# Four-layer graph network over 128 graphs, four graphs per step

A Trainium2 kernel in raw Bass, and a series of changes to it. Each change is traced through the code, then its result is given.

Each step handles a group of four graphs and overlaps three stages: layer 0 attention of group t, layer 1 of group t - 1, and layers 2 and 3 of group t - 2. The tensor, scalar and vector engines walk the same 14 slots per step, and the program order of each inside a slot is fixed by its `step` function. PSUM holds the q and k projections, the layer 0 scores and the layer 3 probability transposes in `S`, the other layer 0 transposes and projections in `T`, attention output in `O`, layer 1 in `M` and the rest of layers 2 and 3 in `L`; most SBUF intermediates of a head are double-buffered by `h % 2`. All cross-engine order comes from semaphores that count upward over the whole run, eight per group for layer 0 heads and four per group for layer 3 heads.

## The inputs

The reference program's inputs, by name, type and shape:

~~~text
x: float32 [128, 128, 128]
adj: float32 [128, 128, 128]
L0_gnn_W_q: float32 [128, 128]
L0_gnn_W_k: float32 [128, 128]
L0_gnn_W_v: float32 [128, 128]
L0_gnn_W_e: float32 [8, 1]
L0_gnn_W_o: float32 [128, 128]
L1_gnn_w_se: float32 [3, 128]
L1_gnn_b_se: float32 [3]
L1_gnn_conv1_w: float32 [128, 128, 1]
L1_gnn_bn1_g: float32 [128]
L1_gnn_bn1_b: float32 [128]
L1_gnn_bn1_m: float32 [128]
L1_gnn_bn1_v: float32 [128]
L1_gnn_conv2_w: float32 [128, 128, 17]
L1_gnn_bn2_g: float32 [128]
L1_gnn_bn2_b: float32 [128]
L1_gnn_bn2_m: float32 [128]
L1_gnn_bn2_v: float32 [128]
L1_gnn_w_msg: float32 [128, 128]
L1_gnn_b_msg: float32 [128]
L1_gnn_w_ih: float32 [384, 256]
L1_gnn_b_ih: float32 [384]
L1_gnn_w_hh: float32 [384, 128]
L1_gnn_b_hh: float32 [384]
L2_gnn_W_w: float32 [128, 128]
L2_gnn_W_b: float32 [128]
L2_gnn_a_w: float32 [256]
L2_gnn_a_b: float32 [1]
L3_gnn_W: float32 [128, 128]
L3_gnn_a: float32 [4, 64]
~~~

## The kernel

This version passes the check below. Parts that the changes do not touch are left out, as marked.

~~~python
from contextlib import ExitStack
import concourse.bass as bass
from concourse import mybir
F32 = mybir.dt.float32
BF16 = mybir.dt.bfloat16
ALU = mybir.AluOpType
ACT = mybir.ActivationFunctionType
AX = mybir.AxisListType.X
N = 128
GB = 4
W = GB * N
GROUPS = N // GB
H0, D0 = 8, 16
H3, D3 = 4, 32
TAPS, PAD = 17, 8
NP = N + 2 * PAD
EPS = 1e-5
NEG0 = -1.0e30
NEG3 = -9.0e15
SLOPE = 0.2
NS = 3
KS = 3 * NS
HC = N + 2
GC = N + H3
DMA = 16
(C_G1, C_B1, C_M1, C_V1, C_G2, C_B2, C_M2, C_V2, C_BIR, C_BIZ, C_BIN, C_BHR, C_BHZ, C_BHN, C_A1, C_A2,
 C_WB) = range(17)
NCOL = 17
R_WE, R_BM, R_WB, R_AB = 0, H0, H0 + N, H0 + 2 * N
NROW = H0 + 2 * N + 1
WQ, WK, WV, WO, W1, WM, WL2, WL2N, WL3, WL3T, WHH = (N * i for i in range(11))
WIC, WIN, WC2 = N * 13, N * 16, N * 19
NMAT = N * (19 + TAPS)
def build(nc, x_n, x_t, adj_n, adj_t, mats, wse, cols, rows, bse, att3, out):
    with ExitStack() as ctx:
        def sb(name, shape, dt=F32):
            return ctx.enter_context(nc.sbuf_tensor(name, shape, dt))
        def ps(name, shape, dt=F32):
            return ctx.enter_context(nc.psum_tensor(name, shape, dt))
        def sem(name):
            return ctx.enter_context(nc.semaphore(name))
# ... lines 42 to 49 left out
        ones = sb("ones", [128, 128])
        headm = sb("headm", [128, H0])
        sel = sb("sel", [KS, 4])
        sel2 = sb("sel2", [KS, 1])
# ... lines 54 to 58 left out
        gb = sb("gb", [128, 2])
        rowb = sb("rowb", [128, H0 + 2 * N + 2])
        brow = sb("brow", [1, 2])
        l2w = sb("l2w", [128, HC])
        l3w = sb("l3w", [128, GC])
        wa2 = sb("wa2", [128, H3])
        wa2b = sb("wa2b", [128, H3, 128])
        we = rowb[:, 0:H0]
        bmsg = rowb[:, H0:H0 + N]
        bl2 = rowb[:, H0 + N:H0 + 2 * N + 2]
        xn = [sb(f"xn{p}", [128, W]) for p in range(2)]
        xt = [sb(f"xt{p}", [128, W]) for p in range(2)]
# ... lines 71 to 75 left out
        kT = sb("kT", [128, W])
        kh = sb("kh", [128, H0, W])
        vpad = sb("vpad", [128, GB * H0 * 32])
        sc0 = sb("sc0", [128, 2, W])
        nm0 = sb("nm0", [128, 2, GB])
# ... lines 81 to 84 left out
        pT0 = sb("pT0", [128, 2, W])
        oT = sb("oT", [128, W])
        r0 = sb("r0", [128, W])
        x1 = sb("x1", [128, W])
# ... lines 89 to 129 left out
        rec3 = sb("rec3", [128, 2, GB])
        p3 = sb("p3", [128, 2, W])
        pT3 = sb("pT3", [128, 2, W])
        o3T = sb("o3T", [128, W])
        r3 = sb("r3", [128, W])
# ... lines 135 to 139 left out
        S = [ps("S0", [128, W]), ps("S1", [128, W])]
        T = ps("T", [128, W])
        O = ps("O", [128, W])
        M = ps("M", [128, 2, W])
        L = ps("L", [128, 2, W])
        names = """wload wcol ones_set pads_set sel_set id_set const_set bn1_ bn2_ bn3_ bn4_ rows_ps rowb_set
            brow_ps brow_set bl2_ps bl2_set wa_ps wa_set wa2b_set prep
            q_ps k_ps v_ps qT_ready kT_ready v_ready mask0_ready mask3_ready oT_ready wo_ps res0_done
            x1t_ps x1T_ready c1_ps hp_ready d_ps dd_ready sq_ready lr_done msg_ps m1_done msg_ready c2_ps
            u_done xc_ready arg_ps em_ready aT_done nmp_ps nmT_ready ghn_ps r_ps tr_ready z_ps tz_ready
            gin_ps rr_done g1_done g2_done n_ready dx_done zd_done y_done yt_ps
            x2t_ps x2T_ready h2_ps hb_done eg_ready hg_done num_ps dn_done rdn_done wr_done r2_done
            x3t_ps x3T_ready h3_ps h3_ready o3T_ready o3n_ps r3_done""".split()
        per_head = """kh_ready qk_ps sc_ready nm_ready exp_done rec_done p_ready tr_ps pT_ready pv_ps
            e3_ps z3_ready l3_done nm3_ready exp3_done rec3_done p3_ready tr3_ps pT3_ready pv3_ps""".split()
        q = {n: sem(n) for n in names + per_head}
        loaded = [sem("loaded0"), sem("loaded1")]
# ... lines 157 to 163 left out
        def g(t, b):
            return t[:, b * N:(b + 1) * N]
        def per(t):
            return t.rearrange("p (b n) -> p b n", b=GB)
        def wide(s):
            return s.unsqueeze(2).broadcast_to([128, GB, N])
        def wait(eng, s, value):
            if isinstance(value, int) and value <= 0:
                return
            eng.wait_ge(s, value)
        def steps(eng, step):
            step(0, 0, True, False, False)
            step(0, 1, True, True, False)
            step(1, 0, True, True, True)
            step(1, 1, True, True, True)
            with eng.Fori(2, GROUPS // 2) as k:
                step(k, 0, True, True, True)
                step(k, 1, True, True, True)
            step(GROUPS // 2, 0, False, True, True)
            step(GROUPS // 2, 1, False, False, True)
        block = ctx.enter_context(nc.Block())
        @block.sync
        def _(sp):
# ... lines 187 to 194 left out
            def load_next(t, p):
                sp.wait_ge(q["v_ps"], t + 1)
                sp.wait_ge(q["res0_done"], t + 1)
                sp.wait_ge(q["mask3_ready"], t + 1)
                load(t + 2, p)
            def store(t, p):
# ... lines 201 to 233 left out
        def _(pool):
# ... lines 235 to 246 left out
            pool.affine_select(out=headm[:, :], in_=headm[:, :], compare_op=ALU.is_ge, fill=0.0, base=0,
                               pattern=[[-D0, H0]], channel_multiplier=1).then_inc(q["id_set"], 1)
            pool.affine_select(out=sel[:, :], in_=sel[:, :], compare_op=ALU.is_ge, fill=0.0, base=0,
                               pattern=[[-NS, 4]], channel_multiplier=1).then_inc(q["id_set"], 1)
            pool.wait_ge(q["id_set"], 3)
            pool.affine_select(out=headm[:, :], in_=headm[:, :], compare_op=ALU.is_ge, fill=0.0, base=D0 - 1,
                               pattern=[[D0, H0]], channel_multiplier=-1).then_inc(q["const_set"], 1)
            pool.affine_select(out=sel[:, :], in_=sel[:, :], compare_op=ALU.is_ge, fill=0.0, base=NS - 1,
                               pattern=[[NS, 4]], channel_multiplier=-1).then_inc(q["const_set"], 1)
# ... lines 256 to 272 left out
            def k_heads(s):
                wait(pool, q["wo_ps"], s)
                pool.wait_ge(q["kT_ready"], s + 1)
                pool.tensor_tensor(kh[:, 0, :], kT[:, :], headm[:, 0:1].broadcast_to([128, W]), ALU.mult)\
                    .then_inc(q["kh_ready"], 1)
                for h in range(1, H0):
                    pool.tensor_scalar(kh[:, h, :], kT[:, :], headm[:, h:h + 1], 1.0, ALU.mult, ALU.mult)\
                        .then_inc(q["kh_ready"], 1)
            def step(k, p, l0, l1, l23):
                t = 2 * k + p
                m, u = t - 1, t - 2
                if l0:
                    k_heads(t)
                if l23:
                    rsqrt(2, u)
                if l1:
                    pool.wait_ge(loaded_t[1 - p], (k + p) * DMA)
                    pool.wait_ge(q["em_ready"], m + 1)
                    wait(pool, q["nmp_ps"], m)
                    pool.tensor_tensor(aT[:, :], em[:, :], at[1 - p][:, :], ALU.mult).then_inc(q["aT_done"], 1)
                if l1:
                    pool.wait_ge(q["n_ready"], m + 1)
                    wait(pool, q["y_done"], m)
                    pool.tensor_tensor(dx[:, :], x1T[:, :], nT[:, :], ALU.subtract)
                    pool.tensor_tensor(nx[:, :], x1T[:, :], nT[:, :], ALU.add).then_inc(q["dx_done"], 1)
                if l0:
                    rsqrt(0, t)
                if l1:
                    rsqrt(1, m)
                if l23:
                    rsqrt(3, u)
            steps(pool, step)
        @block.tensor
        def _(pe):
# ... lines 307 to 319 left out
            def transpose4(dst, src):
                for b in range(GB):
                    last = nc.tensor.transpose(g(dst, b), g(src, b), ident[:, :])
                return last
            def project(s, p, k):
                pe.wait_ge(loaded[p], (k + 1) * 3 * DMA)
                wait(pe, q["sc_ready"], 8 * s)
                mm(S[0][:, :], wm[:, WQ:WQ + N], xt[p][:, :], start=True, stop=True).then_inc(q["q_ps"], 1)
                mm(S[1][:, :], wm[:, WK:WK + N], xt[p][:, :], start=True, stop=True).then_inc(q["k_ps"], 1)
                wait(pe, q["res0_done"], s)
                for b in range(GB):
                    last = mm(g(T, b), g(xt[p], b), wm[:, WV:WV + N], start=True, stop=True)
                last.then_inc(q["v_ps"], 1)
            def scores(s, h):
                if h == 0:
                    pe.wait_ge(q["mask0_ready"], s + 1)
                    pe.wait_ge(q["qT_ready"], s + 1)
                pe.wait_ge(q["kh_ready"], 8 * s + h + 1)
                wait(pe, q["sc_ready"], 8 * s + h - 1)
                mm(S[h % 2][:, :], identb[:, :], mask0[:, :], start=True, stop=False, skip_group_check=True)
                for b in range(GB):
                    last = mm(g(S[h % 2], b), g(qT, b), g(kh[:, h, :], b), start=False, stop=True,
                              skip_group_check=True)
                last.then_inc(q["qk_ps"], 1)
            def probs_T(s, h):
                pe.wait_ge(q["p_ready"], 8 * s + h + 1)
                wait(pe, q["pT_ready"], 8 * s + h)
                if h == 0:
                    pe.wait_ge(q["v_ready"], s + 1)
                transpose4(T, p0[:, h % 2, :]).then_inc(q["tr_ps"], 1)
            def values(s, h):
                pe.wait_ge(q["pT_ready"], 8 * s + h + 1)
                if h == 0:
                    wait(pe, q["oT_ready"], s)
                r = slice(32 * (h // 2), 32 * (h // 2) + 32)
                for b in range(GB):
                    c = (b * H0 + h) * 32
                    last = mm(O[r, b * N:(b + 1) * N], vpad[:, c:c + 32], g(pT0[:, h % 2, :], b),
                              start=(h % 2 == 0 and b == 0), stop=(h % 2 == 1), skip_group_check=True)
                last.then_inc(q["pv_ps"], 1)
            def project_out(s):
                pe.wait_ge(q["oT_ready"], s + 1)
                for b in range(GB):
                    last = mm(g(T, b), g(oT, b), wm[:, WO:WO + N], start=True, stop=True)
                last.then_inc(q["wo_ps"], 1)
            def conv_taps(m, a, z):
                if a == 0:
                    pe.wait_ge(q["hp_ready"], m + 1)
                for t in range(a, z):
                    last = mm(per(M[:, 1, :]), wm[:, WC2 + t * N:WC2 + (t + 1) * N], hp[:, :, t:t + N],
                              start=(t == 0), stop=(t == TAPS - 1), skip_group_check=True)
                if z == TAPS:
                    last.then_inc(q["c2_ps"], 1)
            def gate(bank, j, parts, done):
# ... lines 374 to 377 left out
            def layer1(m, i):
                if i == 0:
                    pe.wait_ge(ln_out[0], m + 1)
                    wait(pe, q["g2_done"], m)
                    transpose4(M[:, 0, :], x1).then_inc(q["x1t_ps"], 1)
                if i == 1:
                    pe.wait_ge(q["x1T_ready"], m + 1)
                    wait(pe, ln_out[1], m)
                    mm(M[:, 1, :], wm[:, W1:W1 + N], x1T[:, :], start=True, stop=True).then_inc(q["c1_ps"], 1)
                    mm(M[0:KS, 0, :], wse_s[:, :], x1T[:, :], start=True, stop=True).then_inc(q["d_ps"], 1)
                if i == 2:
                    pe.wait_ge(q["dd_ready"], m + 1)
                    for b in range(GB):
                        last = mm(g(M[:, 0, :], b), g(x1T, b), wm[:, WM:WM + N], start=True, stop=True)
                    last.then_inc(q["msg_ps"], 1)
                if i == 3:
                    pe.wait_ge(q["lr_done"], m + 1)
                    pe.wait_ge(q["m1_done"], m + 1)
                    for b in range(GB):
                        last = mm(g(M[:, 0, :], b), g(ll, b), g(lr, b), start=True, stop=True)
                    last.then_inc(q["arg_ps"], 1)
                if 2 <= i < 2 + len(TAP_CUTS) - 1:
                    conv_taps(m, TAP_CUTS[i - 2], TAP_CUTS[i - 1])
                if i == 6:
                    pe.wait_ge(q["aT_done"], m + 1)
                    pe.wait_ge(q["msg_ready"], m + 1)
                    for b in range(GB):
                        last = mm(g(M[:, 0, :], b), g(msg, b), g(aT, b), start=True, stop=True)
                    last.then_inc(q["nmp_ps"], 1)
                if i == 8:
                    pe.wait_ge(q["nmT_ready"], m + 1)
                    pe.wait_ge(q["xc_ready"], m + 1)
                    gate(1, 0, [(WHH, x1T), (WIC, xcT), (WIN, nmT)], "r_ps")
                    gate(0, 1, [(WHH, x1T), (WIC, xcT), (WIN, nmT)], "z_ps")
                if i == 9:
                    pe.wait_ge(q["tr_ready"], m + 1)
                    gate(1, 2, [(WHH, x1T)], "ghn_ps")
                    pe.wait_ge(q["tz_ready"], m + 1)
                    gate(0, 2, [(WIC, xcT), (WIN, nmT)], "gin_ps")
                if i == 12:
                    pe.wait_ge(q["y_done"], m + 1)
                    transpose4(M[:, 1, :], yT).then_inc(q["yt_ps"], 1)
            def layers23(t, i, p, l0):
                u = t - 2
                if i == 0:
                    pe.wait_ge(ln_out[1], u + 1)
                    wait(pe, q["r3_done"], u)
                    transpose4(L[:, 0, :], x2).then_inc(q["x2t_ps"], 1)
                if i == 1:
                    pe.wait_ge(q["x2T_ready"], u + 1)
                    for b in range(GB):
                        c = (b % 2) * HC
                        last = mm(L[:, b // 2, c:c + HC], g(x2T, b), l2w[:, :], start=True, stop=True)
                    last.then_inc(q["h2_ps"], 1)
                if i == 3:
                    pe.wait_ge(q["hg_done"], u + 1)
                    for b in range(GB):
                        c = (b % 2) * HC
                        last = mm(L[:, b // 2, c:c + HC], g(at[p], b), hg[:, b, :], start=True, stop=True)
                    last.then_inc(q["num_ps"], 1)
                if i == 5:
                    pe.wait_ge(ln_out[2], u + 1)
                    transpose4(L[:, 0, :], x3).then_inc(q["x3t_ps"], 1)
                if i == 6:
                    pe.wait_ge(q["x3T_ready"], u + 1)
                    for b in range(GB):
                        c = (b % 2) * GC
                        last = mm(L[:, b // 2, c:c + GC], g(x3T, b), l3w[:, :], start=True, stop=True)
                    last.then_inc(q["h3_ps"], 1)
                if 9 <= i < 9 + H3:
                    h = i - 9
                    pe.wait_ge(q["p3_ready"], H3 * u + h + 1)
                    if l0 and h == 0:
                        pe.wait_ge(q["sc_ready"], H0 * t + H0)
                    if h >= 2:
                        pe.wait_ge(q["pT3_ready"], H3 * u + h - 1)
                    transpose4(S[h % 2], p3[:, h % 2, :]).then_inc(q["tr3_ps"], 1)
                if 7 <= i < 7 + H3:
                    h = i - 7
                    if h == 0:
                        pe.wait_ge(q["h3_ready"], u + 1)
                        pe.wait_ge(q["mask3_ready"], u + 1)
                    else:
                        pe.wait_ge(q["z3_ready"], H3 * u + h)
                    mm(L[:, 0, :], wa2b[:, h, :], x3T[:, :], start=True, stop=False)
                    mm(L[:, 0, :], identb[:, :], mask3[p][:, :], start=False, stop=True)\
                        .then_inc(q["e3_ps"], 1)
                if 9 <= i < 9 + H3:
                    h = i - 9
                    pe.wait_ge(q["pT3_ready"], H3 * u + h + 1)
                    for b in range(GB):
                        last = mm(L[32 * h:32 * h + 32, 1, b * N:(b + 1) * N], h3[:, b, h * D3:(h + 1) * D3],
                                  g(pT3[:, h % 2, :], b), start=(b == 0), stop=True, skip_group_check=True)
                    last.then_inc(q["pv3_ps"], 1)
            def layer3_out(u):
                pe.wait_ge(q["o3T_ready"], u + 1)
                pe.wait_ge(q["z3_ready"], H3 * u + H3)
                transpose4(L[:, 0, :], o3T).then_inc(q["o3n_ps"], 1)
            def step(k, p, l0, l1, l23):
                t = 2 * k + p
                for i in range(SLOTS):
                    if l0:
                        if i == 0:
                            project(t, p, k)
                        if 0 <= i - 1 < H0:
                            scores(t, i - 1)
                        if 0 <= i - 3 < H0:
                            probs_T(t, i - 3)
                    if l1:
                        layer1(t - 1, i)
                    if l23:
                        layers23(t, i, p, l0)
                    if l0:
                        if 0 <= i - 3 < H0:
                            values(t, i - 3)
                        if i == H0 + 3:
                            project_out(t)
                    if l23 and i == SLOTS - 1:
                        layer3_out(t - 2)
            steps(pe, step)
        @block.scalar
        def _(act):
            fn = nc.scalar.activation
            def project(s, p, k):
                act.wait_ge(q["q_ps"], s + 1)
                wait(act, q["qk_ps"], 8 * s)
                fn(qT[:, :], S[0][:, :], ACT.Copy, scale=float(D0) ** -0.5).then_inc(q["qT_ready"], 1)
                act.wait_ge(q["k_ps"], s + 1)
                wait(act, q["kh_ready"], 8 * s)
                fn(kT[:, :], S[1][:, :], ACT.Copy).then_inc(q["kT_ready"], 1)
                act.wait_ge(q["v_ps"], s + 1)
                wait(act, q["pv_ps"], 8 * s)
                src = T[:, :].rearrange("p (m e d) -> p m e d", e=2, d=D0)
                dst = vpad[:, :].rearrange("p (m e f d) -> p m e f d", e=2, f=2, d=D0)
                fn(dst[:, :, 0, 0, :], src[:, :, 0, :], ACT.Copy)
                fn(dst[:, :, 1, 1, :], src[:, :, 1, :], ACT.Copy).then_inc(q["v_ready"], 1)
            def exps(s, h):
                act.wait_ge(q["nm_ready"], 8 * s + h + 1)
                wait(act, q["p_ready"], 8 * s + h - 1)
                for b in range(GB):
                    last = fn(g(e0[:, h % 2, :], b), g(sc0[:, h % 2, :], b), ACT.Exp, bias=nm0[:, h % 2, b:b + 1],
                              accum_out=sum0[:, h % 2, b:b + 1])
                last.then_inc(q["exp_done"], 1)
            def probs_T(s, h):
                act.wait_ge(q["tr_ps"], 8 * s + h + 1)
                wait(act, q["pv_ps"], 8 * s + h - 1)
                fn(pT0[:, h % 2, :], T[:, :], ACT.Copy).then_inc(q["pT_ready"], 1)
            def layer1(m, i):
                if i == 0:
                    act.wait_ge(q["x1t_ps"], m + 1)
                    wait(act, q["y_done"], m)
                    fn(x1T[:, :], M[:, 0, :], ACT.Copy).then_inc(q["x1T_ready"], 1)
                if i == 1:
                    act.wait_ge(q["c1_ps"], m + 1)
                    wait(act, q["c2_ps"], m)
                    fn(hp[:, :, PAD:PAD + N], per(M[:, 1, :]), ACT.Relu, bias=bnb[:, 0:1], scale=bns[:, 0:1])\
                        .then_inc(q["hp_ready"], 1)
                    act.wait_ge(q["d_ps"], m + 1)
                    wait(act, q["lr_done"], m)
                    fn(dd[:, :], M[0:KS, 0, :], ACT.Identity, bias=bse_s[:, :]).then_inc(q["dd_ready"], 1)
                if i == 2:
                    act.wait_ge(q["dd_ready"], m + 1)
                    fn(sql[:, :], dd[:, :], ACT.Square, scale=sel[:, 2:3], bias=sel[:, 1:2])
                    fn(sqr[:, :], dd[:, :], ACT.Square, scale=sel[:, 1:2], bias=sel[:, 2:3])\
                        .then_inc(q["sq_ready"], 1)
                    act.wait_ge(q["m1_done"], m + 1)
                    wait(act, q["nmp_ps"], m)
                    fn(msg[:, :], m1[:, :], ACT.Relu).then_inc(q["msg_ready"], 1)
                if i == 3:
                    act.wait_ge(q["arg_ps"], m + 1)
                    wait(act, q["aT_done"], m)
                    fn(em[:, :], M[:, 0, :], ACT.Exp).then_inc(q["em_ready"], 1)
                if i == 7:
                    act.wait_ge(q["nmp_ps"], m + 1)
                    wait(act, q["gin_ps"], m)
                    fn(nmT[:, :], M[:, 0, :], ACT.Copy).then_inc(q["nmT_ready"], 1)
                    act.wait_ge(q["u_done"], m + 1)
                    fn(xcT[:, :], u1[:, :], ACT.Relu, bias=bnb[:, 1:2]).then_inc(q["xc_ready"], 1)
                if i == 8:
                    act.wait_ge(q["r_ps"], m + 1)
                    wait(act, q["rr_done"], m)
                    fn(tr[:, :], M[:, 1, :], ACT.Tanh, bias=gb[:, 0:1], scale=0.5).then_inc(q["tr_ready"], 1)
                    act.wait_ge(q["z_ps"], m + 1)
                    wait(act, q["zd_done"], m)
                    fn(tz[:, :], M[:, 0, :], ACT.Tanh, bias=gb[:, 1:2], scale=0.5).then_inc(q["tz_ready"], 1)
                if i == 10:
                    act.wait_ge(q["g2_done"], m + 1)
                    wait(act, q["dx_done"], m)
                    fn(nT[:, :], g2[:, :], ACT.Tanh, bias=col[:, C_BIN:C_BIN + 1]).then_inc(q["n_ready"], 1)
            def layers23(u, i):
                if i == 0:
                    act.wait_ge(q["x2t_ps"], u + 1)
                    wait(act, q["h2_ps"], u)
                    fn(x2T[:, :], L[:, 0, :], ACT.Copy).then_inc(q["x2T_ready"], 1)
                if i == 1:
                    act.wait_ge(q["hb_done"], u + 1)
                    wait(act, q["wr_done"], u)
                    fn(eg[:, :, :], h2[:, :, N:HC], ACT.Exp).then_inc(q["eg_ready"], 1)
                if i == 5:
                    act.wait_ge(q["x3t_ps"], u + 1)
                    wait(act, q["e3_ps"], H3 * u)
                    fn(x3T[:, :], L[:, 0, :], ACT.Copy).then_inc(q["x3T_ready"], 1)
                if i == 6:
                    act.wait_ge(q["h3_ps"], u + 1)
                    wait(act, q["pv3_ps"], H3 * u)
                    fn(h3[:, :, :].rearrange("p (a b) c -> p a (b c)", a=2), L[:, 0:2, 0:2 * GC], ACT.Copy)\
                        .then_inc(q["h3_ready"], 1)
                if 9 <= i < 9 + H3:
                    h = i - 9
                    act.wait_ge(q["tr3_ps"], H3 * u + h + 1)
                    wait(act, q["pv3_ps"], H3 * u + h - 1)
                    fn(pT3[:, h % 2, :], S[h % 2][:, :], ACT.Copy).then_inc(q["pT3_ready"], 1)
                if 7 <= i < 7 + H3:
                    h = i - 7
                    if h == 0:
                        act.wait_ge(q["h3_ready"], u + 1)
                    act.wait_ge(q["e3_ps"], H3 * u + h + 1)
                    wait(act, q["l3_done"], H3 * u + h - 1)
                    for b in range(GB):
                        last = fn(g(z3[:, h % 2, :], b), g(L[:, 0, :], b), ACT.Identity,
                                  bias=h3[:, b, N + h:N + h + 1])
                    last.then_inc(q["z3_ready"], 1)
                if 8 <= i < 8 + H3:
                    h = i - 8
                    act.wait_ge(q["nm3_ready"], H3 * u + h + 1)
                    wait(act, q["p3_ready"], H3 * u + h - 1)
                    for b in range(GB):
                        last = fn(g(e3[:, h % 2, :], b), g(l3[:, h % 2, :], b), ACT.Exp,
                                  bias=nm3[:, h % 2, b:b + 1], accum_out=sum3[:, h % 2, b:b + 1])
                    last.then_inc(q["exp3_done"], 1)
            act.wait_ge(q["prep"], 1)
            def step(k, p, l0, l1, l23):
                t = 2 * k + p
                for i in range(SLOTS):
                    if l0:
                        if i == 0:
                            project(t, p, k)
                        if 0 <= i - 2 < H0:
                            exps(t, i - 2)
                        if 0 <= i - 3 < H0:
                            probs_T(t, i - 3)
                        if i == H0 + 3:
                            act.wait_ge(q["pv_ps"], 8 * t + 8)
                            wait(act, q["wo_ps"], t)
                            fn(oT[:, :], O[:, :], ACT.Copy).then_inc(q["oT_ready"], 1)
                    if l1:
                        layer1(t - 1, i)
                    if l23:
                        layers23(t - 2, i)
                    if l23 and i == SLOTS - 1:
                        u = t - 2
                        act.wait_ge(q["pv3_ps"], H3 * u + H3)
                        wait(act, q["o3n_ps"], u)
                        fn(o3T[:, :], L[:, 1, :], ACT.Copy).then_inc(q["o3T_ready"], 1)
            steps(act, step)
        @block.vector
        def _(dve):
            v = nc.vector
            dve.wait_ge(q["bn2_"], 1)
            v.tensor_tensor(bns[:, 0:1], bns[:, 0:1], col[:, C_G1:C_G1 + 1], ALU.mult)
            v.tensor_tensor(bns[:, 1:2], bns[:, 1:2], col[:, C_G2:C_G2 + 1], ALU.mult).then_inc(q["bn3_"], 1)
            dve.wait_ge(q["bn3_"], 1)
            v.tensor_tensor(bnt[:, 0:1], bns[:, 0:1], col[:, C_M1:C_M1 + 1], ALU.mult)
            v.tensor_tensor(bnt[:, 1:2], bns[:, 1:2], col[:, C_M2:C_M2 + 1], ALU.mult).then_inc(q["bn3_"], 1)
            v.tensor_tensor(gb[:, :], col[:, C_BIR:C_BIZ + 1], col[:, C_BHR:C_BHZ + 1], ALU.add)\
                .then_inc(q["bn4_"], 1)
            dve.wait_ge(q["bn3_"], 2)
# ... lines 645 to 648 left out
            dve.wait_ge(q["rows_ps"], 1)
            v.tensor_copy(rowb[:, 0:H0 + 2 * N], M[:, 0, 0:H0 + 2 * N])
            dve.wait_ge(q["brow_ps"], 1)
            v.tensor_copy(brow[:, :], M[0:1, 1, 0:2]).then_inc(q["bn4_"], 1)
# ... lines 653 to 664 left out
            dve.wait_ge(q["const_set"], 4)
            v.tensor_copy(rowb[:, H0 + 2 * N:H0 + 2 * N + 2], S[1][:, 0:2]).then_inc(q["prep"], 1)
            dve.wait_ge(q["prep"], 1)
            def layer_norm(i, u, src):
# ... lines 669 to 676 left out
            def layer_norm_end(i, u, src, dst):
                dve.wait_ge(ln_rstd[i], u + 1)
                dve.wait_ge(ln_aggr[i], u + 1)
                for b in range(GB):
                    last = v.tensor_scalar(g(dst, b), g(src, b), meanv[i][:, b, 0:1], rstd[i][:, b:b + 1],
                                           ALU.subtract, ALU.mult)
                last.then_inc(ln_out[i], 1)
# ... lines 684 to 688 left out
            def masks3(s, p):
                wait(dve, q["e3_ps"], H3 * (s - 1))
                v.tensor_scalar(mask3[p][:, :], an[p][:, :], 0.0, NEG3, ALU.is_le, ALU.mult)\
                    .then_inc(q["mask3_ready"], 1)
            def scores(s, h, p):
                dve.wait_ge(q["qk_ps"], 8 * s + h + 1)
                wait(dve, q["exp_done"], 8 * s + h - 1)
                v.scalar_tensor_tensor(out=sc0[:, h % 2, :], in0=an[p][:, :], scalar=we[:, h:h + 1],
                                       in1=S[h % 2][:, :], op0=ALU.mult, op1=ALU.add).then_inc(q["sc_ready"], 1)
                dve.wait_ge(q["sc_ready"], 8 * s + h + 1)
                v.tensor_reduce(nm0[:, h % 2, :], per(sc0[:, h % 2, :]), AX, ALU.max, negate=True)\
                    .then_inc(q["nm_ready"], 1)
# ... lines 701 to 707 left out
            def front_end(s, p):
                dve.wait_ge(q["wo_ps"], s + 1)
                wait(dve, ln_out[0], s)
                v.tensor_tensor(r0[:, :], T[:, :], xn[p][:, :], ALU.add).then_inc(q["res0_done"], 1)
                dve.wait_ge(q["res0_done"], s + 1)
                layer_norm(0, s, r0)
            def layer1(m, i):
                if i == 2:
                    dve.wait_ge(q["msg_ps"], m + 1)
                    wait(dve, q["msg_ready"], m)
                    v.tensor_tensor(per(m1[:, :]), per(M[:, 0, :]),
                                    bmsg.unsqueeze(1).broadcast_to([128, GB, N]), ALU.add)\
                        .then_inc(q["m1_done"], 1)
                    dve.wait_ge(q["sq_ready"], m + 1)
                    dve.wait_ge(q["dd_ready"], m + 1)
                    wait(dve, q["arg_ps"], m)
                    v.scalar_tensor_tensor(out=lr[:, :], in0=dd[:, :], scalar=sel[:, 0:1], in1=sqr[:, :],
                                           op0=ALU.mult, op1=ALU.subtract)
                    v.scalar_tensor_tensor(out=ll[:, :], in0=dd[:, :], scalar=sel2[:, 0:1], in1=sql[:, :],
                                           op0=ALU.mult, op1=ALU.add).then_inc(q["lr_done"], 1)
                if i == 7:
                    dve.wait_ge(q["c2_ps"], m + 1)
                    dve.wait_ge(q["x1T_ready"], m + 1)
                    wait(dve, q["xc_ready"], m)
                    v.scalar_tensor_tensor(out=u1[:, :], in0=M[:, 1, :], scalar=bns[:, 1:2], in1=x1T[:, :],
                                           op0=ALU.mult, op1=ALU.add).then_inc(q["u_done"], 1)
                if i == 9:
                    dve.wait_ge(q["tr_ready"], m + 1)
                    v.tensor_scalar(rr[:, :], tr[:, :], 0.5, 0.5, ALU.mult, ALU.add).then_inc(q["rr_done"], 1)
                if i == 10:
                    dve.wait_ge(q["rr_done"], m + 1)
                    dve.wait_ge(q["ghn_ps"], m + 1)
                    v.scalar_tensor_tensor(out=g1[:, :], in0=M[:, 1, :], scalar=col[:, C_BHN:C_BHN + 1],
                                           in1=rr[:, :], op0=ALU.add, op1=ALU.mult).then_inc(q["g1_done"], 1)
                    dve.wait_ge(q["g1_done"], m + 1)
                    dve.wait_ge(q["gin_ps"], m + 1)
                    wait(dve, q["n_ready"], m)
                    v.tensor_tensor(g2[:, :], M[:, 0, :], g1[:, :], ALU.add).then_inc(q["g2_done"], 1)
                if i == 11:
                    dve.wait_ge(q["dx_done"], m + 1)
                    dve.wait_ge(q["tz_ready"], m + 1)
                    v.scalar_tensor_tensor(out=zd[:, :], in0=tz[:, :], scalar=1.0, in1=dx[:, :],
                                           op0=ALU.add, op1=ALU.mult).then_inc(q["zd_done"], 1)
                    dve.wait_ge(q["zd_done"], m + 1)
                    wait(dve, q["yt_ps"], m)
                    v.scalar_tensor_tensor(out=yT[:, :], in0=zd[:, :], scalar=0.5, in1=nx[:, :],
                                           op0=ALU.mult, op1=ALU.add).then_inc(q["y_done"], 1)
                if i == 12:
                    dve.wait_ge(q["yt_ps"], m + 1)
                    layer_norm(1, m, M[:, 1, :])
                if i == 13:
                    wait(dve, q["x2t_ps"], m)
                    wait(dve, q["r2_done"], m)
                    layer_norm_end(1, m, M[:, 1, :], x2)
            def layers23(u, i):
                if i == 1:
                    dve.wait_ge(q["h2_ps"], u + 1)
                    wait(dve, q["hg_done"], u)
                    for a in range(2):
                        last = v.tensor_tensor(h2[:, 2 * a:2 * a + 2, :],
                                               L[:, a, 0:2 * HC].rearrange("p (b c) -> p b c", c=HC),
                                               bl2.unsqueeze(1).broadcast_to([128, 2, HC]), ALU.add)
                    last.then_inc(q["hb_done"], 1)
                if i == 2:
                    dve.wait_ge(q["hb_done"], u + 1)
                    dve.wait_ge(q["eg_ready"], u + 1)
                    wait(dve, q["num_ps"], u)
                    v.tensor_tensor(hg[:, :, 0:N], h2[:, :, 0:N], wide(eg[:, :, 1]), ALU.mult)
                    v.tensor_copy(hg[:, :, N:HC], eg[:, :, 1:2].broadcast_to([128, GB, 2])).then_inc(q["hg_done"], 1)
                if i == 3:
                    num = L[:, 0:2, 0:2 * HC].rearrange("p a (b c) -> p a b c", c=HC)
                    dve.wait_ge(q["num_ps"], u + 1)
                    v.tensor_tensor(dn[:, :].rearrange("p (a b) -> p a b", a=2), num[:, :, :, N],
                                    eg[:, :, 0].rearrange("p (a b) -> p a b", a=2), ALU.mult)\
                        .then_inc(q["dn_done"], 1)
                    dve.wait_ge(q["dn_done"], u + 1)
                    v.reciprocal(rdn[:, :], dn[:, :]).then_inc(q["rdn_done"], 1)
                    dve.wait_ge(q["rdn_done"], u + 1)
                    v.tensor_tensor(wr[:, :], rdn[:, :], eg[:, :, 0], ALU.mult).then_inc(q["wr_done"], 1)
                    dve.wait_ge(q["wr_done"], u + 1)
                    dve.wait_ge(ln_out[1], u + 1)
                    wait(dve, ln_out[2], u)
                    for b in range(GB):
                        last = v.scalar_tensor_tensor(out=g(r2, b), in0=num[:, b // 2, b % 2, 0:N],
                                                      scalar=wr[:, b:b + 1], in1=g(x2, b),
                                                      op0=ALU.mult, op1=ALU.add)
                    last.then_inc(q["r2_done"], 1)
                    dve.wait_ge(q["r2_done"], u + 1)
                    layer_norm(2, u, r2)
                if i == 4:
                    wait(dve, q["x3t_ps"], u)
                    wait(dve, q["r3_done"], u)
                    layer_norm_end(2, u, r2, x3)
                if 8 <= i < 8 + H3:
                    h = i - 8
                    dve.wait_ge(q["exp3_done"], H3 * u + h + 1)
                    v.reciprocal(rec3[:, h % 2, :], sum3[:, h % 2, :]).then_inc(q["rec3_done"], 1)
                    dve.wait_ge(q["rec3_done"], H3 * u + h + 1)
                    wait(dve, q["tr3_ps"], H3 * u + h - 1)
                    v.tensor_tensor(per(p3[:, h % 2, :]), per(e3[:, h % 2, :]), wide(rec3[:, h % 2, :]),
                                    ALU.mult).then_inc(q["p3_ready"], 1)
                if 7 <= i < 7 + H3:
                    h = i - 7
                    dve.wait_ge(q["z3_ready"], H3 * u + h + 1)
                    wait(dve, q["exp3_done"], H3 * u + h - 1)
                    v.scalar_tensor_tensor(out=l3[:, h % 2, :], in0=z3[:, h % 2, :], scalar=SLOPE,
                                           in1=z3[:, h % 2, :], op0=ALU.mult, op1=ALU.max)\
                        .then_inc(q["l3_done"], 1)
                    dve.wait_ge(q["l3_done"], H3 * u + h + 1)
                    v.tensor_reduce(nm3[:, h % 2, :], per(l3[:, h % 2, :]), AX, ALU.max, negate=True)\
                        .then_inc(q["nm3_ready"], 1)
            def step(k, p, l0, l1, l23):
                t = 2 * k + p
                for i in range(SLOTS):
                    if l0:
                        if i == 0:
                            masks(t, p, k)
                        if 0 <= i - 1 < H0:
                            scores(t, i - 1, p)
                        if 0 <= i - 2 < H0:
                            norm(t, i - 2)
                    if l1:
                        layer1(t - 1, i)
                    if l23:
                        layers23(t - 2, i)
                    if l0:
                        if i == H0 + 3:
                            front_end(t, p)
                        if i == H0 + 4:
                            wait(dve, q["x1t_ps"], t)
                            layer_norm_end(0, t, r0, x1)
                            masks3(t, p)
                    if l23 and i == SLOTS - 1:
                        u = t - 2
                        dve.wait_ge(q["o3n_ps"], u + 1)
                        dve.wait_ge(ln_out[2], u + 1)
                        wait(dve, ln_out[3], u)
                        v.tensor_tensor(r3[:, :], L[:, 0, :], x3[:, :], ALU.add).then_inc(q["r3_done"], 1)
                        dve.wait_ge(q["r3_done"], u + 1)
                        layer_norm(3, u, r3)
                        wait(dve, stored[p], (k - 1) * DMA)
                        layer_norm_end(3, u, r3, xo[p])
            steps(dve, step)
TAP_CUTS = (0, 3, 6, 10, 14, TAPS)
SLOTS = 14
def kernel(**inputs):
    import numpy as np
    import concourse.bacc as bacc
    from concourse.bass_utils import run_bass_kernel_spmd
    i = {n: np.ascontiguousarray(a) for n, a in inputs.items()}
    flat = lambda a: np.ascontiguousarray(a.reshape(N, -1))
    wih = i["L1_gnn_w_ih"].T
    mats = np.concatenate(
        [i["L0_gnn_W_q"].T, i["L0_gnn_W_k"].T, i["L0_gnn_W_v"].T, i["L0_gnn_W_o"].T,
         i["L1_gnn_conv1_w"][:, :, 0].T, i["L1_gnn_w_msg"].T, i["L2_gnn_W_w"].T, i["L2_gnn_W_w"],
         i["L3_gnn_W"], i["L3_gnn_W"].T, i["L1_gnn_w_hh"].T, wih[0:N], wih[N:2 * N],
         i["L1_gnn_conv2_w"].transpose(1, 2, 0).reshape(N, TAPS * N)], axis=1)
    bih, bhh = i["L1_gnn_b_ih"], i["L1_gnn_b_hh"]
    cols = np.stack(
        [i["L1_gnn_bn1_g"], i["L1_gnn_bn1_b"], i["L1_gnn_bn1_m"], i["L1_gnn_bn1_v"],
         i["L1_gnn_bn2_g"], i["L1_gnn_bn2_b"], i["L1_gnn_bn2_m"], i["L1_gnn_bn2_v"],
         bih[0:N], bih[N:2 * N], bih[2 * N:], bhh[0:N], bhh[N:2 * N], bhh[2 * N:],
         i["L2_gnn_a_w"][0:N], i["L2_gnn_a_w"][N:], i["L2_gnn_W_b"]], axis=1)
    rows = np.concatenate([i["L0_gnn_W_e"][:, 0], i["L1_gnn_b_msg"], i["L2_gnn_W_b"], i["L2_gnn_a_b"]])[None, :]
    arrays = {
        "x_n": flat(i["x"].transpose(1, 0, 2)), "x_t": flat(i["x"].transpose(2, 0, 1)),
        "adj_n": flat(i["adj"].transpose(1, 0, 2)), "adj_t": flat(i["adj"].transpose(2, 0, 1)),
        "mats": np.ascontiguousarray(mats),
        "wse": np.ascontiguousarray(np.concatenate([i["L1_gnn_w_se"].T] * 3, axis=1)),
        "cols": np.ascontiguousarray(cols), "rows": np.ascontiguousarray(rows),
        "bse": np.ascontiguousarray(np.concatenate([i["L1_gnn_b_se"]] * 3)[:, None]),
        "att3": i["L3_gnn_a"],
    }
    nc = bacc.Bacc("TRN2", target_bir_lowering=False, num_devices=1)
    args = [nc.dram_tensor(f"in_{n}", a.shape, F32, kind="ExternalInput").ap() for n, a in arrays.items()]
    out = nc.dram_tensor("out_x", (N, N * N), F32, kind="ExternalOutput").ap()
    build(nc, *args, out)
    r = run_bass_kernel_spmd(nc, [{f"in_{n}": a for n, a in arrays.items()}], core_ids=[0])
    return np.ascontiguousarray(r.results[0]["out_x"].reshape(N, N, N).transpose(1, 0, 2))
~~~

## The check

Each version is built for the chip and then run in the instruction-level simulator with its race detector on. The run must end, and the outputs must be finite and agree with the reference within bounds. A version can fail by a data race (a PSUM bank conflict among them), a semaphore race, a deadlock, NaN or inf, wrong values, a read of memory that it has not written, or a refusal by the build. The simulator fills memory that was never written with NaN and refuses most reads of bytes that still belong to an earlier tile.

## Change 1, to the kernel above

~~~diff
--- before.py
+++ after.py
@@ -417,8 +417,7 @@
                 if i == 12:
                     pe.wait_ge(q["y_done"], m + 1)
                     transpose4(M[:, 1, :], yT).then_inc(q["yt_ps"], 1)
-            def layers23(t, i, p, l0):
-                u = t - 2
+            def layers23(u, i, p):
                 if i == 0:
                     pe.wait_ge(ln_out[1], u + 1)
                     wait(pe, q["r3_done"], u)
@@ -447,23 +446,24 @@
                 if 9 <= i < 9 + H3:
                     h = i - 9
                     pe.wait_ge(q["p3_ready"], H3 * u + h + 1)
-                    if l0 and h == 0:
-                        pe.wait_ge(q["sc_ready"], H0 * t + H0)
-                    if h >= 2:
-                        pe.wait_ge(q["pT3_ready"], H3 * u + h - 1)
-                    transpose4(S[h % 2], p3[:, h % 2, :]).then_inc(q["tr3_ps"], 1)
+                    pe.wait_ge(q["z3_ready"], H3 * u + min(h + 2, H3))
+                    if h == H3 - 1:
+                        pe.wait_ge(q["pT3_ready"], H3 * u + h)
+                    transpose4(L[:, 0, :], p3[:, h % 2, :]).then_inc(q["tr3_ps"], 1)
                 if 7 <= i < 7 + H3:
                     h = i - 7
                     if h == 0:
                         pe.wait_ge(q["h3_ready"], u + 1)
-                        pe.wait_ge(q["mask3_ready"], u + 1)
+                    elif h == 1:
+                        pe.wait_ge(q["z3_ready"], H3 * u + 1)
                     else:
-                        pe.wait_ge(q["z3_ready"], H3 * u + h)
+                        pe.wait_ge(q["pT3_ready"], H3 * u + h - 1)
+                    pe.wait_ge(q["mask3_ready"], u + 1)
                     mm(L[:, 0, :], wa2b[:, h, :], x3T[:, :], start=True, stop=False)
                     mm(L[:, 0, :], identb[:, :], mask3[p][:, :], start=False, stop=True)\
                         .then_inc(q["e3_ps"], 1)
-                if 9 <= i < 9 + H3:
-                    h = i - 9
+                if 10 <= i < 10 + H3:
+                    h = i - 10
                     pe.wait_ge(q["pT3_ready"], H3 * u + h + 1)
                     for b in range(GB):
                         last = mm(L[32 * h:32 * h + 32, 1, b * N:(b + 1) * N], h3[:, b, h * D3:(h + 1) * D3],
@@ -471,7 +471,6 @@
                     last.then_inc(q["pv3_ps"], 1)
             def layer3_out(u):
                 pe.wait_ge(q["o3T_ready"], u + 1)
-                pe.wait_ge(q["z3_ready"], H3 * u + H3)
                 transpose4(L[:, 0, :], o3T).then_inc(q["o3n_ps"], 1)
             def step(k, p, l0, l1, l23):
                 t = 2 * k + p
@@ -482,14 +481,14 @@
                         if 0 <= i - 1 < H0:
                             scores(t, i - 1)
                         if 0 <= i - 3 < H0:
-                            probs_T(t, i - 3)
+                            values(t, i - 3)
                     if l1:
                         layer1(t - 1, i)
                     if l23:
-                        layers23(t, i, p, l0)
+                        layers23(t - 2, i, p)
                     if l0:
-                        if 0 <= i - 3 < H0:
-                            values(t, i - 3)
+                        if 0 <= i - 2 < H0:
+                            probs_T(t, i - 2)
                         if i == H0 + 3:
                             project_out(t)
                     if l23 and i == SLOTS - 1:
@@ -543,7 +542,7 @@
                     act.wait_ge(q["m1_done"], m + 1)
                     wait(act, q["nmp_ps"], m)
                     fn(msg[:, :], m1[:, :], ACT.Relu).then_inc(q["msg_ready"], 1)
-                if i == 3:
+                if i == 4:
                     act.wait_ge(q["arg_ps"], m + 1)
                     wait(act, q["aT_done"], m)
                     fn(em[:, :], M[:, 0, :], ACT.Exp).then_inc(q["em_ready"], 1)
@@ -586,7 +585,7 @@
                     h = i - 9
                     act.wait_ge(q["tr3_ps"], H3 * u + h + 1)
                     wait(act, q["pv3_ps"], H3 * u + h - 1)
-                    fn(pT3[:, h % 2, :], S[h % 2][:, :], ACT.Copy).then_inc(q["pT3_ready"], 1)
+                    fn(pT3[:, h % 2, :], L[:, 0, :], ACT.Copy).then_inc(q["pT3_ready"], 1)
                 if 7 <= i < 7 + H3:
                     h = i - 7
                     if h == 0:
@@ -612,18 +611,19 @@
                     if l0:
                         if i == 0:
                             project(t, p, k)
-                        if 0 <= i - 2 < H0:
-                            exps(t, i - 2)
-                        if 0 <= i - 3 < H0:
-                            probs_T(t, i - 3)
-                        if i == H0 + 3:
-                            act.wait_ge(q["pv_ps"], 8 * t + 8)
-                            wait(act, q["wo_ps"], t)
-                            fn(oT[:, :], O[:, :], ACT.Copy).then_inc(q["oT_ready"], 1)
+                        if 0 <= i - 1 < H0:
+                            exps(t, i - 1)
                     if l1:
                         layer1(t - 1, i)
                     if l23:
                         layers23(t - 2, i)
+                    if l0:
+                        if 0 <= i - 2 < H0:
+                            probs_T(t, i - 2)
+                        if i == H0 + 2:
+                            act.wait_ge(q["pv_ps"], 8 * t + 8)
+                            wait(act, q["wo_ps"], t)
+                            fn(oT[:, :], O[:, :], ACT.Copy).then_inc(q["oT_ready"], 1)
                     if l23 and i == SLOTS - 1:
                         u = t - 2
                         act.wait_ge(q["pv3_ps"], H3 * u + H3)
@@ -734,7 +734,6 @@
                 if i == 9:
                     dve.wait_ge(q["tr_ready"], m + 1)
                     v.tensor_scalar(rr[:, :], tr[:, :], 0.5, 0.5, ALU.mult, ALU.add).then_inc(q["rr_done"], 1)
-                if i == 10:
                     dve.wait_ge(q["rr_done"], m + 1)
                     dve.wait_ge(q["ghn_ps"], m + 1)
                     v.scalar_tensor_tensor(out=g1[:, :], in0=M[:, 1, :], scalar=col[:, C_BHN:C_BHN + 1],
@@ -798,8 +797,8 @@
                     wait(dve, q["x3t_ps"], u)
                     wait(dve, q["r3_done"], u)
                     layer_norm_end(2, u, r2, x3)
-                if 8 <= i < 8 + H3:
-                    h = i - 8
+                if 9 <= i < 9 + H3:
+                    h = i - 9
                     dve.wait_ge(q["exp3_done"], H3 * u + h + 1)
                     v.reciprocal(rec3[:, h % 2, :], sum3[:, h % 2, :]).then_inc(q["rec3_done"], 1)
                     dve.wait_ge(q["rec3_done"], H3 * u + h + 1)
@@ -848,7 +847,7 @@
                         wait(dve, stored[p], (k - 1) * DMA)
                         layer_norm_end(3, u, r3, xo[p])
             steps(dve, step)
-TAP_CUTS = (0, 3, 6, 10, 14, TAPS)
+TAP_CUTS = (0, 2, 5, 8, 11, 14, TAPS)
 SLOTS = 14
 def kernel(**inputs):
     import numpy as np
~~~

The change moves the layer 3 probability transposes from S into L[:, 0, :], reorders the attention and layer slots on the tensor, scalar and vector engines, and spreads the convolution taps over six slots. Two things are to be checked: whether each write of L[:, 0, :] follows the z3 or pT3 read of its previous contents, and whether the reordered waits on pT_ready, pT3_ready and p3_ready form no cycle.

From the layer 3 scores on, the tensor engine writes `L[:, 0, :]` in the order score 0, score 1, transpose 0, score 2, transpose 1, score 3, transpose 2, transpose 3, `o3T`. Score 0 waits for `h3_ready`, score 1 for `z3_ready` 4u + 1. Transposes 0, 1, 2 wait for `H3 * u + min(h + 2, H3)`, so 4u + 2, 3, 4: scores 1, 2, 3 are read. Scores 2 and 3 wait for `pT3_ready` 4u + 1 and 4u + 2, and transpose 3 for 4u + 3. `layer3_out` waits for `o3T_ready`, behind `pv3_ps` 4u + 4, behind `pT3_ready` 4u + 4. Each write follows its read.

In slot 9 the vector engine's p3 of head 0 needs exp3 of slot 8 and stands before l3 of head 2. Transpose 0, pT3 copy, score 2, z3, l3 then follow in queue order; slot 10 repeats this one head on. Slots 11 and 12 use exp3 of slots 10 and 11. `probs_T` closes slot h + 2 on both engines, and `values` of that head stands in slot h + 3. Each of these waits points backward.

Verdict: it passes the check.

Result: the version passed the check.

## Change 2, to the kernel above

~~~diff
--- before.py
+++ after.py
@@ -456,14 +456,16 @@
                     h = i - 7
                     if h == 0:
                         pe.wait_ge(q["h3_ready"], u + 1)
-                        pe.wait_ge(q["mask3_ready"], u + 1)
+                    elif h == 1:
+                        pe.wait_ge(q["z3_ready"], H3 * u + 1)
                     else:
-                        pe.wait_ge(q["z3_ready"], H3 * u + h)
+                        pe.wait_ge(q["pT3_ready"], H3 * u + h - 1)
+                    pe.wait_ge(q["mask3_ready"], u + 1)
                     mm(L[:, 0, :], wa2b[:, h, :], x3T[:, :], start=True, stop=False)
                     mm(L[:, 0, :], identb[:, :], mask3[p][:, :], start=False, stop=True)\
                         .then_inc(q["e3_ps"], 1)
-                if 9 <= i < 9 + H3:
-                    h = i - 9
+                if 10 <= i < 10 + H3:
+                    h = i - 10
                     pe.wait_ge(q["pT3_ready"], H3 * u + h + 1)
                     for b in range(GB):
                         last = mm(L[32 * h:32 * h + 32, 1, b * N:(b + 1) * N], h3[:, b, h * D3:(h + 1) * D3],
~~~

The change makes the layer 3 score matmuls of heads 2 and 3 wait on pT3_ready instead of z3_ready, and moves the pv3_ps matmuls one slot later. Two things are to be checked: whether reaching that pT3_ready count implies that z3 of the preceding head has been read out of L[:, 0, :], and whether the tr3_ps, pT3_ready and e3_ps waits can all be met in program order.

Score 2 overwrites `L[:, 0, :]` after `pe.wait_ge(q["pT3_ready"], H3 * u + h - 1)`, a count of 4u + 1; score 3 waits for 4u + 2. The scalar engine raises these in slots 9 and 10. Its z3 reads of heads 1 and 2 sit in slots 8 and 9, each followed by an exp3 block whose `exp3_done` feeds p3, the transpose and only then the pT3 copy. The Trainium skill's TensorE page states that the ScalarE queue is strict FIFO, so those z3 reads come before that exp3 block and the counts imply them. Head 1 keeps `z3_ready` 4u + 1.

In slot 9 transpose 0 needs `p3_ready` 4u + 1 from vector slot 8. The pT3 copy stands before z3 of head 2 on the scalar engine, so it releases score 2, and `e3_ps` 4u + 3 then releases z3. Slot 10 does this for transpose 1 and score 3. The value matmuls fill slots 10 to 13; pT3 copies 2 and 3 need `pv3_ps` 4u + 1 and 4u + 2, from slots 10 and 11. The last precedes `layer3_out`.

Verdict: it passes the check.

Result: the version passed the check.

## Change 3, on top of change 1

~~~diff
--- before.py
+++ after.py
@@ -462,8 +462,8 @@
                     mm(L[:, 0, :], wa2b[:, h, :], x3T[:, :], start=True, stop=False)
                     mm(L[:, 0, :], identb[:, :], mask3[p][:, :], start=False, stop=True)\
                         .then_inc(q["e3_ps"], 1)
-                if 10 <= i < 10 + H3:
-                    h = i - 10
+                if 9 <= i < 9 + H3:
+                    h = i - 9
                     pe.wait_ge(q["pT3_ready"], H3 * u + h + 1)
                     for b in range(GB):
                         last = mm(L[32 * h:32 * h + 32, 1, b * N:(b + 1) * N], h3[:, b, h * D3:(h + 1) * D3],
~~~

The change issues the layer 3 value matmuls of each head one slot earlier, in the slot of that head's probability transpose. Two things are to be checked: whether the tensor engine's earlier wait on pT3_ready depends on no instruction queued behind it, and whether pT3 and the quadrant of L[:, 1, :] for head h are ready when the matmuls of that head start.

In slot 9 the tensor engine issues transpose 0, score 2, then the moved block, which waits for `pT3_ready` 4u + 1. The pT3 copy that raises it waits for `tr3_ps` 4u + 1, from the transpose in front, and `pv3_ps` 4u - 1, already passed. Transpose 0 needs p3 of head 0, which the vector engine issues ahead of its l3 block from exp3 of slot 8. Score 2 already waits for the same 4u + 1, and in slot 10 score 3 for the same 4u + 2. In slots 11 and 12 the copies need `pv3_ps` 4u + 1 and 4u + 2, raised in slots 9 and 10. The scalar engine's `probs_T` stands after `layers23`, so it blocks none of them.

`pT3[:, h % 2, :]` is filled by the copy that raises the awaited count, and head h + 2 refills it only at `pv3_ps` 4u + h + 1. Partitions 32h to 32h + 31 of `L[:, 1, :]` last held the h3 projection, whose read raised `h3_ready` before score 0 in slot 7. Heads use separate quadrants, so both are ready.

Verdict: it passes the check.

Result: the version passed the check.

## Change 4, on top of change 1

~~~diff
--- before.py
+++ after.py
@@ -797,8 +797,8 @@
                     wait(dve, q["x3t_ps"], u)
                     wait(dve, q["r3_done"], u)
                     layer_norm_end(2, u, r2, x3)
-                if 9 <= i < 9 + H3:
-                    h = i - 9
+                if 8 <= i < 8 + H3:
+                    h = i - 8
                     dve.wait_ge(q["exp3_done"], H3 * u + h + 1)
                     v.reciprocal(rec3[:, h % 2, :], sum3[:, h % 2, :]).then_inc(q["rec3_done"], 1)
                     dve.wait_ge(q["rec3_done"], H3 * u + h + 1)
@@ -847,7 +847,7 @@
                         wait(dve, stored[p], (k - 1) * DMA)
                         layer_norm_end(3, u, r3, xo[p])
             steps(dve, step)
-TAP_CUTS = (0, 2, 5, 8, 11, 14, TAPS)
+TAP_CUTS = (0, 3, 6, 10, 14, TAPS)
 SLOTS = 14
 def kernel(**inputs):
     import numpy as np
~~~

The change computes rec3 and p3 one slot earlier on the vector engine and returns the convolution taps to five slots. Two things are to be checked: whether the vector engine's earlier wait on exp3_done can be met without the l3 and nm3 work queued behind it, and whether the taps accumulated in M[:, 1, :] are complete at c2_ps before u1 is computed.

p3 of head h now sits in vector slot h + 8, ahead of l3 of head h + 1 in that slot, and waits for `exp3_done` 4u + h + 1. That exp3 runs in scalar slot h + 8 and needs `nm3_ready` 4u + h + 1 from vector slot h + 7. In front of it, for heads 0 to 2, stands z3 of head h + 1, which needs `l3_done` 4u + h, for heads 1 and 2 from vector slot h + 6 and for head 0 from before this step, and its score. For heads 1 and 2 that score waits for `pT3_ready` 4u + h, hence for transpose h - 1, hence for p3 of head h - 1 in vector slot h + 7. For head 0 the score waits for `z3_ready` 4u + 1 of slot 7. Nothing asks for the l3 or nm3 queued behind.

`TAP_CUTS` has six entries, so `conv_taps` runs in slots 2 to 6 over 0-3, 3-6, 6-10, 10-14 and 14-17: all 17 taps once. `start` holds only for tap 0, and `c2_ps` hangs on tap 16. The Trainium skill's TensorE page states that matmuls complete in program order. The vector engine waits for `c2_ps` m + 1 in slot 7, so `u1` reads a full sum.

Verdict: it passes the check.

Result: the version passed the check.

## Change 5, on top of change 1

~~~diff
--- before.py
+++ after.py
@@ -417,7 +417,8 @@
                 if i == 12:
                     pe.wait_ge(q["y_done"], m + 1)
                     transpose4(M[:, 1, :], yT).then_inc(q["yt_ps"], 1)
-            def layers23(u, i, p):
+            def layers23(t, i, p, l0):
+                u = t - 2
                 if i == 0:
                     pe.wait_ge(ln_out[1], u + 1)
                     wait(pe, q["r3_done"], u)
@@ -485,10 +486,10 @@
                     if l1:
                         layer1(t - 1, i)
                     if l23:
-                        layers23(t - 2, i, p)
+                        layers23(t, i, p, l0)
                     if l0:
-                        if 0 <= i - 2 < H0:
-                            probs_T(t, i - 2)
+                        if 0 <= i - 3 < H0:
+                            values(t, i - 3)
                         if i == H0 + 3:
                             project_out(t)
                     if l23 and i == SLOTS - 1:
~~~

The change passes t and l0 to the tensor engine's layers23, and the call after it becomes values(t, i - 3) in place of probs_T(t, i - 2). Two things are to be checked: whether every tr_ps count that the scalar engine's probs_T waits for is still produced, and whether each head's values accumulates into O, and increments pv_ps, exactly once per step.

`transpose4(T, p0[:, h % 2, :]).then_inc(q["tr_ps"], 1)` stands in the tensor engine's `probs_T`. The slot loop, printed whole, now calls `project`, `scores`, `values`, `layer1`, `layers23`, `values` again, `project_out` and `layer3_out`; `probs_T` is not called. In step 0 the scalar engine finishes `exps` of heads 0 and 1 and, closing slot 2, waits in `probs_T(s, 0)` for `tr_ps` 1. The tensor engine issues scores 0, 1, 2 and in slot 3 enters `values(0, 0)`, which waits for `pT_ready` 1. That count comes from the scalar copy behind its own wait. The vector engine consumes three score heads and in slot 4 waits for `qk_ps` 4, which the tensor engine cannot issue. All three stand still.

`values` runs twice per head in slots 3 to 10, so `pv_ps` would gain 16 per step where the oT copy counts 8. For odd heads `start` is false in both passes, so `O` would add them twice. This second fault is never reached, because the very first `values` call already waits for `pT_ready` 1.

Verdict: it deadlocks.

Result: the version deadlocked.

~~~text
DeadlockException: Deadlock detected!
simulate(): machine quiescent with 40 timeline(s) still parked — deadlock:
  core 0 I-203: parked on SemWait { wait: SyncWait { sync_type: semaphore, id: 213, ant_name: Some("ln_aggr0"), wait_mode: sem_ge_imm, wait_value: Some(1), wait_reg: None }, receive_overhead_ns: 35 }
  core 0 I-205: parked on DeviceAcquire { device: Engine { engine: Pool, component: WAIT_STAGE }, role: OTHER, parts: DeviceParts { mask: 65535, mode: 0 } }
  core 0 I-207: parked on DeviceAcquire { device: Engine { engine: Pool, component: WAIT_STAGE }, role: OTHER, parts: DeviceParts { mask: 65535, mode: 0 } }
  core 0 I-2376: parked on SemWait { wait: SyncWait { sync_type: semaphore, id: 190, ant_name: Some("tr_ps"), wait_mode: sem_ge_imm, wait_value: Some(1), wait_reg: None }, receive_overhead_ns: 8 }
[cut]
~~~
